# A change to a kernel

A Trainium2 kernel in raw Bass. Each change is traced through the code before it is run; then its result is given, and at the end why.

## The inputs

From the reference program:

~~~python
kernel_name = 'mk_perceiver_d1_seqx_r4_9c0083'
~~~

The reference program's inputs, by name, type and shape:

~~~text
x: float32 [2, 256, 256]
ctx_1024: float32 [2, 4096, 256]
L0_xattn_w_q: float32 [256, 1024]
L0_xattn_w_k: float32 [256, 1024]
L0_xattn_w_v: float32 [256, 1024]
L0_xattn_w_o: float32 [1024, 256]
L0_attn_Wq: float32 [256, 1024]
L0_attn_Wkv: float32 [256, 2048]
L0_attn_Wo: float32 [1024, 256]
L0_attn_pre_proj: float32 [16, 16]
L0_attn_post_proj: float32 [16, 16]
L0_attn_mem_k: float32 [16, 16, 64]
L0_attn_mem_v: float32 [16, 16, 64]
L0_ffn_w_gate: float32 [768, 256]
L0_ffn_w_up: float32 [768, 256]
L0_ffn_w_down: float32 [256, 768]
~~~

## The kernel

This version passes the check below. Parts that the changes do not touch are left out, as marked.

~~~python
from contextlib import ExitStack
import concourse.bass as bass
from concourse import mybir
F32 = mybir.dt.float32
F32R = mybir.dt.float32r
ALU = mybir.AluOpType
ACT = mybir.ActivationFunctionType
X = mybir.AxisListType.X
P = 128
BATCH, SEQ, D = 2, 256, 256
CTX = 4096
HEADS, DH = 16, 64
INNER = HEADS * DH
TOK_TILES = BATCH * SEQ // P
QT = SEQ // P
DC = D // P
# ... lines 17 to 22 left out
    def sbuf(self, name, shape, dtype=F32):
        return self.stack.enter_context(self.nc.sbuf_tensor(name, shape, dtype))
    def psum(self, name, shape, dtype=F32):
        return self.stack.enter_context(self.nc.psum_tensor(name, shape, dtype))
    def sem(self, name):
        return self.stack.enter_context(self.nc.semaphore(name))
# ... lines 29 to 31 left out
NORMALISED = 3 * TOK_TILES
# ... lines 33 to 52 left out
def cross_attention(nc, x, ctx_in, w_q, w_k, w_v, w_o, x_res, ident):
# ... lines 54 to 60 left out
    V_TILES = HALF // STEPS
    A, B = 0, 1
    with ExitStack() as stack:
# ... lines 64 to 76 left out
        xn = prob_sum[:, 0, :].rearrange("p (t d) -> p t d", t=TOK_TILES)
# ... lines 78 to 106 left out
        norm_chain = r.sem("norm_chain")
        inverse_std = r.sem("inverse_std")
        xT_made = r.sem("xT_made")
# ... lines 110 to 140 left out
        y_added = r.sem("y_added")
# ... lines 142 to 189 left out
        def _(sp):
# ... lines 191 to 197 left out
            for b in range(BATCH):
                for n in range(b * LOADS, (b + 1) * LOADS):
                    slot, before = slot_of(n)
# ... lines 201 to 245 left out
        def _(act):
# ... lines 247 to 251 left out
            def copy_v(b, i, parity, j):
                for m, half, for_next in v_pieces(b, i, parity, j):
                    act.wait_ge(v_made, v_before(b, i) + m + 1)
                    src = v_bank(m)[:, :].rearrange("p (t d) -> p t d", t=V_TILES)
# ... lines 256 to 398 left out
        def _(pe):
            mm = pe.matmul
            pe.wait_ge(ident_made, 2)
            def transpose_context(n):
                slot, before = slot_of(n)
# ... lines 404 to 413 left out
            def transpose_x():
                pe.wait_ge(norm_chain, NORMALISED)
                for c in range(DC):
                    for t in range(TOK_TILES):
                        last = pe.transpose(k_ps[c][:, t * P:(t + 1) * P], xn[:, t, c * P:(c + 1) * P], ident[:, :])
                    last.then_inc(xT_made, 1)
# ... lines 420 to 427 left out
            def project_k(it, j):
                passes = passes_of()
# ... lines 430 to 433 left out
            def project_v(it, b, i, parity, j, tiles=None):
                passes = passes_of()
                pieces = v_pieces(b, i, parity, j)
# ... lines 437 to 439 left out
                for (m, half, for_next), t in todo:
                    if t == 0 and m == 0:
                        wait_past(pe, y_added, it)
# ... lines 443 to 499 left out
            def body(it, b, i, parity):
# ... lines 501 to 504 left out
                for j in range(STEPS):
# ... lines 506 to 508 left out
                    if is_first(i):
                        pe.wait_ge(ctx_low, DC * (j + 1 if b == 0 else (b + 1) * LOADS))
# ... lines 511 to 513 left out
                    if j == 2 and is_first(i):
                        pe.wait_ge(ctx_low, DC * (b + 1) * LOADS)
# ... lines 516 to 547 left out
            for b in range(BATCH):
# ... lines 549 to 552 left out
                if b == 0:
                    pe.wait_ge(xT_copied, DC)
# ... lines 555 to 562 left out
SA_STEPS = SEQ // STEP_ROWS
RING = 3
LOW = -3.0e38
PADDED = MEM + SEQ
# ... lines 567 to 569 left out
FF = 768
FC = FF // P
BLOCK = 32
NB = FF * D // P // BLOCK
W_MAX = 2.0 ** 3 - 1.0
ROUND = 1.5 * 2.0 ** 23
TINY = 1e-12
WT_BANKS = FF * D // P // 512
GATE, UP, DOWN = range(3)
W_OPS = 9
W_PARTS = 6
def load_ffn_weight(sp, dst, w, loaded):
    sp.dma_start(dst.rearrange("p (t i) -> p t i", t=w.shape[0] // P),
                 w.rearrange("(t p) i -> p t i", p=P)).then_inc(loaded, 16)
def quantise_weight(dve, part, w, scales, chain, done):
    blocks = [P, NB, BLOCK]
    w = w.rearrange("p (b k) -> p b k", k=BLOCK)
    top, bottom, scale, inverse = (scales[:, n, :] for n in range(4))
    if part == 0:
        dve.tensor_reduce(top, w, X, ALU.max).then_inc(chain, 1)
    elif part == 1:
        dve.tensor_reduce(bottom, w, X, ALU.min).then_inc(chain, 1)
    elif part == 2:
        dve.wait_ge(chain, done + 2)
        dve.scalar_tensor_tensor(top, bottom, -1.0, top, ALU.mult, ALU.max).then_inc(chain, 1)
        dve.wait_ge(chain, done + 3)
        dve.tensor_scalar(scale, top, 1.0 / W_MAX, TINY, ALU.mult, ALU.max).then_inc(chain, 1)
        dve.wait_ge(chain, done + 4)
        dve.reciprocal(inverse, scale).then_inc(chain, 1)
    elif part == 3:
        dve.wait_ge(chain, done + 5)
        dve.tensor_tensor(w, w, inverse.unsqueeze(2).to_broadcast(blocks), ALU.mult).then_inc(chain, 1)
    elif part == 4:
        dve.wait_ge(chain, done + 6)
        dve.tensor_scalar(w, w, ROUND, ROUND, ALU.add, ALU.subtract).then_inc(chain, 1)
        dve.wait_ge(chain, done + 7)
        dve.tensor_scalar(w, w, W_MAX, -W_MAX - 1.0, ALU.min, ALU.max).then_inc(chain, 1)
    else:
        dve.wait_ge(chain, done + 8)
        dve.tensor_tensor(w, w, scale.unsqueeze(2).to_broadcast(blocks), ALU.mult).then_inc(chain, 1)
def transpose_weight(pe, w, row_tiles, k, out, ident):
# ... lines 611 to 617 stand in the diff
        LATE = SEQ - SECOND * STEP_ROWS
        shared = r.sbuf("shared", [P, HEADS * (SEQ + LATE)])
        wq_sb = shared[:, 0:DC * INNER].rearrange("p (c n) -> p c n", c=DC)
# ... lines 621 to 628 stand in the diff
        normed = r.sbuf("normed", [P, PAIRS * SEQ])
        xn = normed[:, 0:TOK_TILES * D].rearrange("p (t d) -> p t d", t=TOK_TILES)
        xnT = r.sbuf("xnT2", [P, DC, BATCH * PADDED + TAIL_ROWS - TAIL])
        xnT_tokens = xnT[:, :, 0:BATCH * PADDED].rearrange("p c (b n) -> p c b n", b=BATCH)[:, :, :, MEM:PADDED]
        outT = normed[:, :].rearrange("p (k i) -> p k i", k=PAIRS)
        stats = r.sbuf("stats2", [P, TOK_TILES, 6])
        moments = r.sbuf("moments2", [P, TOK_TILES, 2])
        power = r.sbuf("power2", [P, TOK_TILES])
        q_sb = r.sbuf("q_sb", [P, PAIRS, BATCH * SEQ])
        kT = r.sbuf("kT", [P, PAIRS, BATCH, KEYS])
        v_sb = r.sbuf("v_sb", [P, TOK_TILES, INNER])
# ... lines 640 to 658 left out
        bank = [r.psum(f"bank{n}", [P, 2, 512]) for n in range(4)]
# ... lines 660 to 662 left out
        hidden_in = r.sem("hidden_in")
        hidden_chain = r.sem("hidden_chain")
        hidden_made = r.sem("hidden_made2")
        hidden_copied = r.sem("hidden_copied2")
        small_in = r.sem("small_in")
        norm_chain = r.sem("norm_chain2")
        inverse_std = r.sem("inverse_std2")
        xT_made = r.sem("xT_made2")
# ... lines 671 to 682 left out
        regrouped = [[r.sem(f"regrouped_{eng}{pair}") for pair in range(PAIRS)] for eng in ("sp", "pool")]
# ... lines 684 to 697 left out
        y_added = r.sem("y_added2")
# ... lines 699 to 702 left out
        def mix_places(n, at, end):
            ring = [bank[2][:, 0, :], bank[2][:, 1, :], bank[3][:, 0, :]][n % RING]
            if end <= 512 // GPS:
                return [ring.rearrange("p (g c) -> p g c", g=GPS)[:, :, at:end]]
            return [ring[:, at:end].unsqueeze(1), bank[3][:, 1, at:end].unsqueeze(1)]
        def mix_group(n, g, keys):
            places = mix_places(n, 0, keys)
            return places[0][:, g, :] if len(places) == 1 else places[g][:, 0, :]
        def places_until(n):
            return n + n // SA_STEPS
        def projection_bank(n):
# ... lines 714 to 719 stand in the diff
            return MEM + (s + 1) * STEP_ROWS
        def regroup(eng, b, t, half):
            if b > 0:
                eng.wait_ge(mix_made, (b - 1) * SA_STEPS + (t + 1) * SA_STEPS // QT)
            for h in range(half, HEADS, 2):
                n = (b * QT + t) * PAIRS + h // 2
                eng.wait_ge(dots_copied[n % 2], n // 2 + 1)
                keys = dot_keys(t)
                eng.dma_start(grouped[h * ROWS:(h + 1) * ROWS, t, :, 0:keys], dots_sb[:, h, 0:keys]
# ... lines 729 to 731 left out
        def _(sp):
            sp.dma_start(wq_sb, w_q.rearrange("(c p) n -> p c n", p=P)).then_inc(wq_in, 16)
            sp.dma_start(wkv_sb, w_kv.rearrange("(c p) n -> p c n", p=P)).then_inc(wkv_in, 16)
            sp.dma_start(proj_sb[:, 0, :], pre_proj).then_inc(small_in, 16)
            sp.dma_start(proj_sb[:, 1, :], post_proj).then_inc(small_in, 16)
# ... lines 737 to 743 stand in the diff
                for t in range(QT):
                    regroup(sp, b, t, 0)
                if b == 0:
                    for eng in range(2):
                        sp.wait_ge(proj_copied[eng], NPROJ // 2)
                    for m in range(BATCH):
                        sp.dma_start(v_sb[0:MEM, m * QT, :].rearrange("m (h d) -> m h d", h=HEADS),
                                     mem_v.rearrange("h m d -> m h d")).then_inc(memv_in, 16)
        @block.gpsimd
        def _(pool):
# ... lines 754 to 765 left out
            for b in range(BATCH):
# ... lines 767 to 769 left out
                for s in range(RING):
                    n = b * SA_STEPS + s
                    if n >= RING:
                        pool.wait_ge(post_made, n - RING + 1)
                    pool.memset(expd[:, n % RING, :, step_keys(s):KEYS], 0.0).then_inc(tail_zero, 1)
# ... lines 775 to 777 left out
        def copy_projection(copy, n):
            kind, m = projections[n]
            src = projection_bank(n)
# ... lines 781 to 790 left out
        def copy_dots(eng, scaled_copy, n):
# ... lines 792 to 794 left out
            eng.wait_ge(dots_made, n + 1)
            if n >= PAIRS:
                for half in range(2):
                    eng.wait_ge(regrouped[half][pair], 16 * (n // PAIRS))
# ... lines 799 to 808 left out
        def _(act):
            def copy(out, src):
                return act.activation(out, src, ACT.Copy)
# ... lines 812 to 817 left out
            def exponentials(n):
                keys = step_keys(n % SA_STEPS)
                act.wait_ge(neg_done, n + 1)
                if n >= RING:
                    act.wait_ge(post_made, n - RING + 1)
                    act.wait_ge(inv_done, n - RING + 1)
                for g in range(GPS):
                    act.activation(expd[:, n % RING, g, 0:keys], mix_group(n, g, keys), ACT.Exp,
                                   bias=neg_top[:, n % RING, g:g + 1], accum_out=total[:, n % RING, g:g + 1]
                                   ).then_inc(exp_done, 1)
            def copy_mixed(n):
                act.wait_ge(post_made, n + 1)
                copy(mixed_place(n, mixed[0]), mixed_source(n, P, 0, 0)).then_inc(mixed_by_act, 1)
# ... lines 831 to 836 left out
                    copy_dots(act, scaled_copy, m - 1)
            if (PAIRS - 1) % 2 == 0:
                copy_dots(act, scaled_copy, PAIRS - 1)
            for n in range(PAIRS, 2 * PAIRS):
                if n % 2 == 0:
# ... lines 842 to 852 stand in the diff
                    if n >= first + 2:
                        copy_mixed(n - 2)
                copy_mixed(first + SA_STEPS - 2)
                copy_mixed(first + SA_STEPS - 1)
                if b < BATCH - 1:
                    copy_scores(b + 1, 0)
                for n in range(b * PAIRS, (b + 1) * PAIRS):
                    act.wait_ge(out_made, n + 1)
                    copy(outT[:, n % PAIRS, :], bank[2 + n % 2][:, 0, 0:SEQ]).then_inc(out_copied, 1)
# ... lines 862 to 864 left out
        def _(dve):
            normalise_rows(dve, x_res, xn, stats, moments, norm_chain, inverse_std)
            dve.wait_ge(padded, 1)
            for c in range(DC):
                dve.wait_ge(xT_made, c + 1)
# ... lines 870 to 877 left out
            for b in range(BATCH):
                dve.tensor_copy(kT[:, :, b, 0:MEM], bank[1][:, 1, 0:P].rearrange("p (k m) -> p k m", m=MEM)
                                ).then_inc(memk_copied, 1)
            dve.wait_ge(kron_chain, 2)
            for n in range(2):
                dve.tensor_tensor(kron[:, n, :, :], rep[:, n, :].unsqueeze(2).to_broadcast([P, HEADS, ROWS]),
                                  same_row[:, :].unsqueeze(1).to_broadcast([P, HEADS, ROWS]), ALU.mult
                                  ).then_inc(kron_chain, 1)
            dve.wait_ge(consts, 3 + GPS * STEP_ROWS)
            dve.tensor_tensor(weighted[:, :], same_row[:, :], columns[:, 0, 0:ROWS], ALU.mult).then_inc(kron_chain, 1)
            dve.wait_ge(kron_chain, 5)
            dve.tensor_reduce(row_of[:, :], weighted[:, :], X, ALU.add).then_inc(kron_chain, 1)
            dve.wait_ge(kron_chain, 6)
# ... lines 891 to 897 stand in the diff
                    copy_projection(dve.tensor_copy, n)
                    m, part = n // 2 // W_PARTS, n // 2 % W_PARTS
                    if m > UP:
                        continue
                    if m > 0 and part == 0:
                        dve.wait_ge(hidden_chain, m * W_OPS)
                    quantise_weight(dve, part, hidden_w[m], w_scales, hidden_chain, m * W_OPS)
            def scaled_copy(out, src):
                return dve.tensor_scalar(out, src, SCALE, None, ALU.mult)
            def maximum(n):
                keys = step_keys(n % SA_STEPS)
                dve.wait_ge(mix_made, n + 1)
                lasts, places = mix_places(n, keys - STEP_ROWS, keys), mix_places(n, 0, keys)
                per = GPS // len(places)
                for m, last in enumerate(lasts):
                    dve.tensor_tensor(last, last, causal[:, m * per:(m + 1) * per, :], ALU.add).then_inc(masked, 1)
                for m, place in enumerate(places):
                    dve.wait_ge(masked, places_until(n) + m + 1)
                    dve.tensor_reduce(top[:, n % RING, m * per:(m + 1) * per], place, X, ALU.max).then_inc(top_done, 1)
                dve.wait_ge(top_done, places_until(n + 1) if len(places) > 1 else places_until(n) + 1)
                if n >= RING:
                    dve.wait_ge(exp_done, GPS * (n - RING + 1))
                dve.tensor_scalar(neg_top[:, n % RING, :], top[:, n % RING, :], -1.0, None, ALU.mult).then_inc(neg_done, 1)
            def invert(n):
                dve.wait_ge(exp_done, GPS * (n + 1))
                dve.reciprocal(inv_total[:, n % RING, :], total[:, n % RING, :]).then_inc(inv_done, 1)
                dve.wait_ge(inv_done, n + 1)
                if n >= RING:
                    dve.wait_ge(post_made, n - RING + 1)
                for g in range(GPS):
                    dve.tensor_scalar(kron_scaled[:, n % RING, g, :], kron[:, 1, :, :], inv_total[:, n % RING, g:g + 1],
                                      None, ALU.mult).then_inc(kron_done, 1)
# ... lines 930 to 953 left out
            for b in range(BATCH):
                first = b * SA_STEPS
                for n in range(first, first + SA_STEPS):
                    maximum(n)
                    if n >= first + 1:
                        invert(n - 1)
                    if n >= first + 2:
                        copy_mixed(n - 2)
                invert(first + SA_STEPS - 1)
                copy_mixed(first + SA_STEPS - 2)
                copy_mixed(first + SA_STEPS - 1)
# ... lines 965 to 970 stand in the diff
                                      ).then_inc(y_added, 1)
        @block.tensor
        def _(pe):
            mm = pe.matmul
            pe.wait_ge(norm_chain, NORMALISED)
            for c in range(DC):
                for t in range(TOK_TILES):
                    last = pe.transpose(bank[0][:, c, t * P:(t + 1) * P], xn[:, t, c * P:(c + 1) * P], ident[:, :])
                last.then_inc(xT_made, 1)
            pe.wait_ge(xT_copied, DC)
# ... lines 981 to 988 left out
            def project(n):
# ... lines 990 to 997 left out
                for c in range(DC):
# ... lines 999 to 1002 left out
                    else:
                        at = INNER + (m % 2) * 512
                        first = m // 2 // QT * PADDED + m // 2 % QT * P
# ... lines 1006 to 1017 left out
            def dots(n):
# ... lines 1019 to 1022 left out
                for half in range(2):
                    tokens = (b * QT + t) * P
# ... lines 1025 to 1028 left out
            def mix(n):
# ... lines 1030 to 1035 left out
                if n >= RING:
                    pe.wait_ge(exp_done, GPS * (n - RING + 1))
# ... lines 1038 to 1042 left out
            def post(n):
                b, s = n // SA_STEPS, n % SA_STEPS
                pe.wait_ge(kron_done, GPS * (n + 1))
                pe.wait_ge(tail_zero, b * RING + min(s + 1, RING))
# ... lines 1047 to 1081 left out
            def dots_of_pair(m):
                for eng in range(2):
                    pe.wait_ge(proj_copied[eng], m + 1)
# ... lines 1085 to 1096 left out
            for eng in range(2):
                pe.wait_ge(proj_copied[eng], NPROJ // 2)
            for m in (GATE, UP):
                pe.wait_ge(hidden_chain, (m + 1) * W_OPS)
                for k in range(4 * WT_BANKS):
                    at = m * WT_BANKS + k // 4
                    if k % 4 == 0 and at >= 4:
                        pe.wait_ge(hidden_copied, at - 3)
                    last = transpose_weight(pe, hidden_w[m], FC, k, hidden_bank(at)[:, k % 4 * P:(k % 4 + 1) * P], ident)
                    if k % 4 == 3:
                        last.then_inc(hidden_made, 1)
            pe.wait_ge(hidden_copied, 2 * WT_BANKS)
            pe.wait_ge(wo_in, 16)
            for b in range(BATCH):
                first = b * SA_STEPS
                for eng in range(2):
# ... lines 1113 to 1121 stand in the diff
                pe.wait_ge(mixed_by_dve, late_steps(first + SA_STEPS))
                pe.wait_ge(memv_in, 16 * BATCH)
                if b < BATCH - 1:
                    all_dots(b + 1, 0)
                for n in range(b * PAIRS, (b + 1) * PAIRS):
                    product_with_v(n)
                if b < BATCH - 1:
                    all_dots(b + 1, 1)
# ... lines 1130 to 1145 stand in the diff
        moments = r.sbuf("moments3", [P, TOK_TILES, 2])
        power = r.sbuf("power3", [P, TOK_TILES])
# ... lines 1148 to 1390 stand in the diff
                    mem_k, mem_v, w_gate, w_up, w_down, out):
    with ExitStack() as stack:
        r = Resources(nc, stack)
# ... lines 1394 to 1403 stand in the diff
_OUTS = [((2, 256, 256), 'float32')]
def kernel(**inputs):
    import numpy as _np
    import concourse.bacc as _bacc
    from concourse import mybir as _mybir
    from concourse.bass_utils import run_bass_kernel_spmd as _run
# ... lines 1410 to 1422 left out
~~~

## The check

Each version is built for the chip and then run in the instruction-level simulator with its race detector on. The run must end, and the outputs must be finite and agree with the reference within bounds. A version can fail by a data race, a semaphore race, a deadlock, NaN or inf, wrong values, a read of memory that it has not written, or a refusal by the build. The simulator fills memory that was never written with NaN and refuses most reads of bytes that still belong to an earlier tile. The race detector takes semaphore waits and drains, with what follows from them, as order. Queue order serves between TensorE's matmuls and transposes, except in the row-tile case below; on another engine it does not order a compute instruction's write after an earlier compute instruction's read, whatever the distance. It also counts as data races, when nothing orders them, two engines on one PSUM bank and 32-partition quadrant, reads included; two matmuls from different row tiles of one tiling mode into one bank and quadrant; and two Pool instructions in which different Q7 cores both read or both write the same 16 partitions, the cores being counted from each operand's start partition. A wait on an engine's compute instruction covers its earlier compute instructions. Most reads of SBUF or PSUM bytes last written under another tensor's name are refused, padding included.

## Change 1, to the kernel above

~~~diff
--- before.py
+++ after.py
@@ -611,7 +611,7 @@
     width = FF * D // P // row_tiles
     c, t = k // row_tiles, k % row_tiles
     return pe.transpose(out, w[:, t * width + c * P:t * width + (c + 1) * P], ident[:, :])
-def self_attention(nc, w_q, w_kv, w_o, pre_proj, post_proj, mem_k, mem_v, w_gate, w_up, hidden_wT,
+def self_attention(nc, w_q, w_kv, w_o, pre_proj, post_proj, mem_k, mem_v, w_gate, w_up, w_down, ffn_wT,
                    x_res, ident):
     with ExitStack() as stack:
         r = Resources(nc, stack)
@@ -621,8 +621,8 @@
         wkv_sb = shared[:, DC * INNER:3 * DC * INNER].rearrange("p (c n) -> p c n", c=DC)
         mixed = [shared[:, 0:HEADS * SEQ].rearrange("p (k i) -> p k i", k=HEADS),
                  shared[:, HEADS * SEQ:].rearrange("p (k i) -> p k i", k=HEADS)]
-        wide = r.sbuf("wide", [P, HEADS * SEQ])
-        hidden_w = [wide[:, n * FF * D // P:(n + 1) * FF * D // P] for n in (GATE, UP)]
+        wide = r.sbuf("wide", [P, 3 * FF * D // P])
+        hidden_w = [wide[:, n * FF * D // P:(n + 1) * FF * D // P] for n in (GATE, UP, DOWN)]
         mixed_tail = r.sbuf("mixed_tail", [BATCH * TAIL_ROWS, HEADS, STEP_ROWS])
         w_scales = r.sbuf("w_scales", [P, 4, NB])
         wo_sb = r.sbuf("wo_sb", [P, PAIRS, D])
@@ -714,6 +714,8 @@
             return bank[2 + n % 4 // 2][:, n % 2, :]
         def hidden_bank(n):
             return bank[2 + n // 2 % 2][:, n % 2, :]
+        def down_bank(n):
+            return bank[n % WT_BANKS // 2][:, n % WT_BANKS % 2, :]
         def dot_keys(t):
             return MEM + (t + 1) * P
         def step_keys(s):
@@ -737,7 +739,7 @@
             for pair in range(PAIRS):
                 sp.dma_start(memk_sb[pair * MEM:(pair + 1) * MEM, :, :],
                              mem_k[2 * pair:2 * pair + 2].rearrange("h m d -> m h d")).then_inc(small_in, 16)
-            for n, w in ((GATE, w_gate), (UP, w_up)):
+            for n, w in ((GATE, w_gate), (UP, w_up), (DOWN, w_down)):
                 load_ffn_weight(sp, hidden_w[n], w, hidden_in)
             sp.dma_start(wo_sb[:, :, :], w_o.rearrange("(c p) n -> p c n", p=P)).then_inc(wo_in, 16)
             for b in range(BATCH):
@@ -842,11 +844,16 @@
                     copy_dots(act, scaled_copy, n)
                     copy_projections(NQK + n - PAIRS - 0, NQK + n - PAIRS + 2 - 0)
             copy_projections(NQK + PAIRS, NPROJ)
+            def copy_weight(n, src):
+                act.wait_ge(hidden_made, n + 1)
+                copy(ffn_wT[:, n // WT_BANKS, n % WT_BANKS * 512:(n % WT_BANKS + 1) * 512], src
+                     ).then_inc(hidden_copied, 1)
             for n in range(2 * WT_BANKS):
-                act.wait_ge(hidden_made, n + 1)
-                copy(hidden_wT[:, n // WT_BANKS, n % WT_BANKS * 512:(n % WT_BANKS + 1) * 512], hidden_bank(n)
-                     ).then_inc(hidden_copied, 1)
+                copy_weight(n, hidden_bank(n))
             for b in range(BATCH):
+                if b > 0:
+                    for n in range(2 * WT_BANKS, 3 * WT_BANKS):
+                        copy_weight(n, down_bank(n))
                 first = b * SA_STEPS
                 for n in range(first, first + SA_STEPS):
                     exponentials(n)
@@ -891,7 +898,7 @@
             dve.tensor_scalar(causal[:, :, :], columns[:, :, :], row_of[:, 0:1], LOW, ALU.is_gt, ALU.mult
                               ).then_inc(kron_chain, 1)
             dve.wait_ge(kron_chain, 7)
-            dve.wait_ge(hidden_in, 32)
+            dve.wait_ge(hidden_in, 48)
             def copy_projections(first, end):
                 for n in range(first + 1, end, 2):
                     dve.wait_ge(proj_made, n + 1)
@@ -965,6 +972,11 @@
                 if b < BATCH - 1:
                     for t in range(QT):
                         copy_scores(b + 1, t)
+                if b == 0:
+                    for part in range(W_PARTS):
+                        if part == 0:
+                            dve.wait_ge(hidden_chain, DOWN * W_OPS)
+                        quantise_weight(dve, part, hidden_w[DOWN], w_scales, hidden_chain, DOWN * W_OPS)
                 for n in range(b * QT, (b + 1) * QT):
                     dve.wait_ge(y_made, n + 1)
                     dve.tensor_tensor(x_res[:, n, :], x_res[:, n, :], bank[2 + n % 2][:, 1, 0:D], ALU.add
@@ -1113,9 +1125,17 @@
                     pe.wait_ge(dots_copied[eng], (b + 1) * QT * PAIRS // 2)
                 if b > 0:
                     pe.wait_ge(y_added, b * QT)
+                    pe.wait_ge(hidden_chain, 3 * W_OPS)
+                    for k in range(4 * WT_BANKS):
+                        out = down_bank(k // 4)[:, k % 4 * P:(k % 4 + 1) * P]
+                        last = transpose_weight(pe, hidden_w[DOWN], DC, k, out, ident)
+                        if k % 4 == 3:
+                            last.then_inc(hidden_made, 1)
                 for n in range(first, first + SA_STEPS + RING - 1):
                     if n < first + SA_STEPS:
                         mix(n)
+                    if n == first + RING - 1 and b > 0:
+                        pe.wait_ge(hidden_copied, 3 * WT_BANKS)
                     if n >= first + RING - 1:
                         post(n - RING + 1)
                 pe.wait_ge(mixed_by_act, first + SA_STEPS)
@@ -1130,16 +1150,13 @@
                 pe.wait_ge(out_copied, (b + 1) * PAIRS)
                 for n in range(b * QT, (b + 1) * QT):
                     output(n)
-def gated_ffn(nc, w_down, hidden_wT, x_res, out, ident):
+def gated_ffn(nc, ffn_wT, x_res, out, ident):
     A_MAX = 2.0 ** 15 - 1.0
     U_STEPS = 65536.0
     N = BATCH * SEQ
-    TOP, BOTH, SCL, INV = FC, FC + 1, FC + 2, FC + 3
+    TOP, BOTH, SCL, INV, PRE = FC, FC + 1, FC + 2, FC + 3, FC + 4
     with ExitStack() as stack:
         r = Resources(nc, stack)
-        w_down_sb = r.sbuf("w_down_sb", [P, FF * D // P])
-        w_scales = r.sbuf("w_scales3", [P, 4, NB])
-        downT = r.sbuf("downT", [P, FC, D])
         xn = r.sbuf("xn3", [P, TOK_TILES, D])
         xqT = r.sbuf("xqT", [P, DC, N])
         stats = r.sbuf("stats3", [P, TOK_TILES, 6])
@@ -1148,243 +1165,258 @@
         gate = r.sbuf("gate", [P, FC, N])
         up = r.sbuf("up", [P, FC, N])
         sig = r.sbuf("sig", [P, FC, N])
-        magnitude = r.sbuf("magnitude", [P, 4, N])
-        limits = r.sbuf("limits", [P, 5, FC + 4])
-        round_bias = r.sbuf("round_bias", [P, 1])
+        limits = r.sbuf("limits", [P, 5, FC + 5])
+        moves = r.sbuf("moves", [P, 2])
+        warm = r.sbuf("warm", [P, 3])
         bank = [r.psum(f"ffn_bank{n}", [P, 512]) for n in range(8)]
-        w_in = r.sem("w_in3")
+        downT = ffn_wT[:, DOWN, :].rearrange("p (c d) -> p c d", c=FC)
         norm_chain = r.sem("norm_chain3")
         inverse_std = r.sem("inverse_std3")
-        w_chain = r.sem("w_chain")
-        magnitude_made = r.sem("magnitude_made")
-        magnitude_read = r.sem("magnitude_read")
+        warmed = r.sem("warmed")
+        moves_set = r.sem("moves_set")
+        xT_made = r.sem("xT_made3")
+        peak_read = r.sem("peak_read")
         top_found = r.sem("top_found")
         peak = r.sem("peak")
         scaled = r.sem("scaled")
-        q_chain = r.sem("q_chain")
-        up_chain = r.sem("up_chain")
-        bias_ready = r.sem("bias_ready")
-        first_pass = r.sem("first_pass")
-        sig_scaled = r.sem("sig_scaled")
-        xqT_made = r.sem("xqT_made")
-        xqT_copied = r.sem("xqT_copied")
-        wT_made = r.sem("wT_made")
-        wT_copied = r.sem("wT_copied")
+        x_moved = r.sem("x_moved")
+        x_chain = r.sem("x_chain")
         hidden_made = r.sem("hidden_made")
         hidden_copied = r.sem("hidden_copied")
+        gate_moved = r.sem("gate_moved")
+        gate_chain = r.sem("gate_chain")
         sig_made = r.sem("sig_made")
         sig_chain = r.sem("sig_chain")
-        multiplied = r.sem("multiplied")
+        up_moved = r.sem("up_moved")
+        up_held = r.sem("up_held")
+        up_back = r.sem("up_back")
+        gated = r.sem("gated")
+        gated_moved = r.sem("gated_moved")
+        gated_chain = r.sem("gated_chain")
+        product = r.sem("product")
+        product_moved = r.sem("product_moved")
+        product_chain = r.sem("product_chain")
         y_made = r.sem("y_made3")
         y_added = r.sem("y_added3")
         stored = r.sem("stored")
         INPUT, GATES, UPS, GATED, PRODUCT = range(5)
-        CHUNKS = [TOK_TILES * D // 512, FC, FC, FC, FC]
+        CHUNKS = [1, FC, FC, FC, FC]
         BEFORE = [sum(CHUNKS[:n]) for n in range(6)]
-        PIECES = [1, 3, 0, 3, TOK_TILES]
-        PASSES = 3
-        def order(which):
-            n = PIECES[which]
-            if which in (INPUT, GATES, UPS):
-                return [(m, k) for m in range(PASSES) for k in range(n)]
-            rest = [(m, k) for k in range(1, n) for m, k in ((1, k), (2, k - 1)) if k > 0]
-            return [(0, 0), (1, 0), (2, 0)] + rest + [(2, n - 1)]
-        ROUNDED = [sum(len(order(m)) for m in range(n + 1)) for n in range(5)]
-        def pass_count(which, m, k):
-            return ROUNDED[which] - len(order(which)) + order(which).index((m, k)) + 1
+        SCALES = [2, 2, 2, 3, 3]
+        SCALED = [sum(SCALES[:n + 1]) for n in range(5)]
         thirds = [slice(k * FC // 3, (k + 1) * FC // 3) for k in range(3)]
-        def round_pass(eng, which, m, t):
-            inverse, scale = limits[:, which, INV:INV + 1], limits[:, which, SCL:SCL + 1]
-            one, two, op_one, op_two = ((inverse, ROUND, ALU.mult, ALU.add),
-                                        (ROUND, A_MAX, ALU.subtract, ALU.min),
-                                        (-A_MAX - 1.0, scale, ALU.max, ALU.mult))[m]
-            return eng.tensor_scalar(t, t, one, two, op_one, op_two)
-        def pieces(which):
-            if which == INPUT:
-                return [xn[:, :, :].rearrange("p t d -> p (t d)")]
-            if which == PRODUCT:
-                return [sig[:, :, t * P:(t + 1) * P] for t in range(TOK_TILES)]
-            tensor = {GATES: gate, UPS: up, GATED: sig}[which]
-            return [tensor[:, piece, :] for piece in thirds]
+        tokens = [slice(t * P, (t + 1) * P) for t in range(TOK_TILES)]
         def hidden_bank(n):
             return bank[n % 6]
+        def scale_of(which):
+            return limits[:, which, SCL:SCL + 1]
+        def inverse_of(which):
+            return limits[:, which, INV:INV + 1]
         block = stack.enter_context(nc.Block())
         @block.sync
         def _(sp):
-            load_ffn_weight(sp, w_down_sb[:, :], w_down, w_in)
             for t in range(TOK_TILES):
                 sp.wait_ge(y_added, t + 1)
                 sp.dma_start(out.rearrange("b (t p) d -> p (b t) d", p=P)[:, t, :], x_res[:, t, :]).then_inc(stored, 16)
             sp.wait_ge(stored, 16 * TOK_TILES)
         @block.gpsimd
         def _(pool):
-            pool.memset(round_bias[:, :], ROUND).then_inc(bias_ready, 1)
             invert_std(pool, moments, power, norm_chain, inverse_std)
+            pool.memset(moves[:, 0:1], ROUND).then_inc(moves_set, 1)
+            pool.memset(moves[:, 1:2], -ROUND).then_inc(moves_set, 1)
             for n in range(5):
                 pool.wait_ge(top_found, n + 1)
                 pool.partition_all_reduce(limits[:, n, BOTH:BOTH + 1], limits[:, n, TOP:TOP + 1], P,
                                           bass.bass_isa.ReduceOp.max).then_inc(peak, 1)
-                if n == UPS:
-                    pool.wait_ge(hidden_copied, 2 * FC)
-                    pool.wait_ge(scaled, 2 * UPS + 2)
-                    round_pass(pool, UPS, 0, up[:, :, :].rearrange("p c n -> p (c n)")).then_inc(up_chain, 1)
-                    pool.wait_ge(up_chain, 1)
         @block.scalar
         def _(act):
-            def magnitudes(which, c, src):
-                n = BEFORE[which] + c
-                if n >= 4:
-                    act.wait_ge(magnitude_read, n - 3)
-                act.activation(magnitude[:, n % 4, :], src, ACT.Abs).then_inc(magnitude_made, 1)
-            act.wait_ge(norm_chain, NORMALISED)
-            xflat = xn[:, :, :].rearrange("p t d -> p (t d)")
-            for c in range(CHUNKS[INPUT]):
-                magnitudes(INPUT, c, xflat[:, c * 512:(c + 1) * 512])
-            for which, place in ((GATES, gate), (UPS, up)):
-                for c in range(FC):
-                    n = (which - GATES) * FC + c
-                    act.wait_ge(hidden_made, n + 1)
-                    act.activation(place[:, c, :], hidden_bank(n)[:, :], ACT.Copy).then_inc(hidden_copied, 1)
-                    magnitudes(which, c, hidden_bank(n)[:, :])
-                    if which == UPS and c >= FC - len(thirds):
-                        k = c - FC + len(thirds)
-                        act.wait_ge(q_chain, pass_count(GATES, 2, k))
-                        act.activation(sig[:, thirds[k], :], gate[:, thirds[k], :], ACT.Sigmoid).then_inc(sig_made, 1)
-                    if which == UPS and c % 2 == 1:
-                        n = c // 2
-                        act.wait_ge(wT_made, n + 1)
-                        act.activation(downT[:, 2 * n:2 * n + 2, :].rearrange("p c d -> p (c d)"),
-                                       bank[6 + n % 2][:, :], ACT.Copy).then_inc(wT_copied, 1)
-            act.wait_ge(bias_ready, 1)
+            def move(which, t, src):
+                return act.activation(t, src, ACT.Identity, bias=moves[:, 0:1], scale=inverse_of(which))
+            def copy_hidden(n, place):
+                act.wait_ge(hidden_made, n + 1)
+                act.activation(place, hidden_bank(n)[:, :], ACT.Copy).then_inc(hidden_copied, 1)
+            act.wait_ge(moves_set, 2)
+            act.activation(warm[:, 2:3], moves[:, 0:1], ACT.Sigmoid).then_inc(warmed, 1)
+            act.wait_ge(scaled, SCALED[INPUT])
+            act.wait_ge(xT_made, DC)
+            move(INPUT, xqT[:, 1, :], bank[7][:, :]).then_inc(x_moved, 1)
+            for c in range(FC):
+                copy_hidden(c, gate[:, c, :])
+            copy_hidden(FC, up[:, 0, :])
+            act.wait_ge(scaled, SCALED[GATES])
+            act.wait_ge(hidden_copied, FC)
+            for k in (1, 2):
+                move(GATES, gate[:, thirds[k], :], gate[:, thirds[k], :]).then_inc(gate_moved, 1)
+                copy_hidden(FC + k, up[:, k, :])
             for k, piece in enumerate(thirds):
-                act.wait_ge(sig_made, k + 1)
-                act.activation(sig[:, piece, :], sig[:, piece, :], ACT.Identity, bias=round_bias[:, 0:1],
-                               scale=U_STEPS).then_inc(sig_scaled, 1)
-            for which in (GATED, PRODUCT):
-                for c in range(FC):
-                    act.wait_ge(multiplied, (which - GATED) * FC + c + 1)
-                    magnitudes(which, c, sig[:, c, :])
-                act.wait_ge(scaled, 2 * which + 2)
-                for t in pieces(which)[1:]:
-                    act.activation(t, t, ACT.Identity, bias=round_bias[:, 0:1], scale=limits[:, which, INV:INV + 1]
-                                   ).then_inc(first_pass, 1)
+                act.wait_ge(gate_chain, 3 if k == 0 else 3 + 2 * k)
+                act.activation(sig[:, piece, :], gate[:, piece, :], ACT.Sigmoid).then_inc(sig_made, 1)
+                copy_hidden(FC + 3 + k, up[:, 3 + k, :])
+            act.wait_ge(scaled, SCALED[UPS])
+            act.wait_ge(hidden_copied, 2 * FC)
+            for piece in thirds:
+                move(UPS, up[:, piece, :], up[:, piece, :]).then_inc(up_moved, 1)
+            for k, piece in enumerate(thirds):
+                act.wait_ge(up_held, k + 1)
+                act.activation(up[:, piece, :], up[:, piece, :], ACT.Identity, bias=moves[:, 1:2]).then_inc(up_back, 1)
+            act.wait_ge(scaled, SCALED[GATED])
+            for piece in thirds[1:]:
+                move(GATED, sig[:, piece, :], sig[:, piece, :]).then_inc(gated_moved, 1)
+            act.wait_ge(scaled, SCALED[PRODUCT])
+            for piece in tokens[1:]:
+                move(PRODUCT, sig[:, :, piece], sig[:, :, piece]).then_inc(product_moved, 1)
         @block.vector
         def _(dve):
-            def maximum(which, c):
-                n = BEFORE[which] + c
-                dve.wait_ge(magnitude_made, n + 1)
-                dve.tensor_reduce(limits[:, which, c:c + 1], magnitude[:, n % 4, :], X, ALU.max
-                                  ).then_inc(magnitude_read, 1)
-            def find_scale(which):
+            def move(which, t, src):
+                return dve.tensor_scalar(t, src, inverse_of(which), ROUND, ALU.mult, ALU.add)
+            def hold(t):
+                return dve.tensor_scalar(t, t, ROUND + A_MAX, ROUND - A_MAX - 1.0, ALU.min, ALU.max)
+            def back(which, t):
+                return dve.tensor_scalar(t, t, ROUND, scale_of(which), ALU.subtract, ALU.mult)
+            def largest(which, c, src):
+                dve.tensor_reduce(limits[:, which, c:c + 1], src, X, ALU.max, apply_absolute_value=True
+                                  ).then_inc(peak_read, 1)
+            def find_top(which):
                 a = limits[:, which, :]
-                dve.wait_ge(magnitude_read, BEFORE[which + 1])
+                dve.wait_ge(peak_read, BEFORE[which + 1])
                 dve.tensor_reduce(a[:, TOP:TOP + 1], a[:, 0:CHUNKS[which]], X, ALU.max).then_inc(top_found, 1)
+            def find_scale(which, unit=1.0, pre=None):
+                a = limits[:, which, :]
+                done = SCALED[which] - SCALES[which]
                 dve.wait_ge(peak, which + 1)
-                dve.tensor_scalar(a[:, SCL:SCL + 1], a[:, BOTH:BOTH + 1], 1.0 / A_MAX, TINY, ALU.mult, ALU.max
-                                  ).then_inc(scaled, 1)
-                dve.wait_ge(scaled, 2 * which + 1)
+                dve.tensor_scalar(a[:, SCL:SCL + 1], a[:, BOTH:BOTH + 1], 1.0 / A_MAX if pre is None else pre,
+                                  TINY * unit, ALU.mult, ALU.max).then_inc(scaled, 1)
+                dve.wait_ge(scaled, done + 1)
                 dve.reciprocal(a[:, INV:INV + 1], a[:, SCL:SCL + 1]).then_inc(scaled, 1)
-                dve.wait_ge(scaled, 2 * which + 2)
-            def round_pieces(which):
-                for m, k in order(which):
-                    if m == 1 and k > 0 and which in (GATED, PRODUCT):
-                        before = PIECES[GATED] - 1 if which == PRODUCT else 0
-                        dve.wait_ge(first_pass, before + k)
-                    elif m > 0:
-                        dve.wait_ge(q_chain, pass_count(which, m - 1, k))
-                    round_pass(dve, which, m, pieces(which)[k]).then_inc(q_chain, 1)
-            def multiply(which, factor):
-                for c in range(FC):
-                    dve.tensor_tensor(sig[:, c, :], sig[:, c, :], factor[:, c, :], ALU.mult).then_inc(multiplied, 1)
-                    if c >= 2:
-                        maximum(which, c - 2)
-                maximum(which, FC - 2)
-                maximum(which, FC - 1)
+                dve.wait_ge(scaled, done + 2)
             normalise_rows(dve, x_res, xn, stats, moments, norm_chain, inverse_std)
-            for c in range(CHUNKS[INPUT]):
-                maximum(INPUT, c)
             dve.wait_ge(norm_chain, NORMALISED)
+            largest(INPUT, 0, xn[:, :, :].rearrange("p t d -> p (t d)"))
+            find_top(INPUT)
             find_scale(INPUT)
-            round_pieces(INPUT)
+            dve.wait_ge(xT_made, DC)
+            move(INPUT, xqT[:, 0, :], bank[6][:, :]).then_inc(x_chain, 1)
+            dve.wait_ge(x_chain, 1)
+            hold(xqT[:, 0, :]).then_inc(x_chain, 1)
+            dve.wait_ge(x_moved, 1)
+            hold(xqT[:, 1, :]).then_inc(x_chain, 1)
             for c in range(DC):
-                dve.wait_ge(xqT_made, c + 1)
-                dve.tensor_copy(xqT[:, c, :], bank[6 + c][:, :]).then_inc(xqT_copied, 1)
-            dve.wait_ge(w_in, 16)
-            for part in range(W_PARTS // 2):
-                quantise_weight(dve, part, w_down_sb[:, :], w_scales, w_chain, 0)
+                dve.wait_ge(x_chain, 2 + c)
+                back(INPUT, xqT[:, c, :]).then_inc(x_chain, 1)
             for c in range(FC):
-                maximum(GATES, c)
-                if c < W_PARTS // 2:
-                    quantise_weight(dve, W_PARTS // 2 + c, w_down_sb[:, :], w_scales, w_chain, 0)
-            dve.wait_ge(hidden_copied, FC)
+                dve.wait_ge(hidden_made, c + 1)
+                largest(GATES, c, hidden_bank(c)[:, :])
+            find_top(GATES)
             find_scale(GATES)
-            round_pieces(GATES)
+            for k, piece in enumerate(thirds):
+                t = gate[:, piece, :]
+                if k == 0:
+                    dve.wait_ge(hidden_copied, FC // 3)
+                    move(GATES, t, t).then_inc(gate_chain, 1)
+                    dve.wait_ge(gate_chain, 1)
+                else:
+                    dve.wait_ge(gate_moved, k)
+                hold(t).then_inc(gate_chain, 1)
+                dve.wait_ge(gate_chain, 2 + 2 * k)
+                back(GATES, t).then_inc(gate_chain, 1)
+                dve.wait_ge(hidden_made, FC + k + 1)
+                largest(UPS, k, hidden_bank(FC + k)[:, :])
+            for k, piece in enumerate(thirds):
+                t = sig[:, piece, :]
+                if k < 2:
+                    dve.wait_ge(hidden_made, FC + 4 + k)
+                    largest(UPS, 3 + k, hidden_bank(FC + 3 + k)[:, :])
+                if k == 2:
+                    dve.wait_ge(hidden_made, 2 * FC)
+                    largest(UPS, FC - 1, hidden_bank(2 * FC - 1)[:, :])
+                    find_top(UPS)
+                dve.wait_ge(sig_made, k + 1)
+                dve.tensor_scalar(t, t, U_STEPS, ROUND, ALU.mult, ALU.add).then_inc(sig_chain, 1)
+                dve.wait_ge(sig_chain, 2 * k + 1)
+                dve.tensor_scalar(t, t, ROUND + U_STEPS - 1.0, ROUND, ALU.min, ALU.max).then_inc(sig_chain, 1)
+            find_scale(UPS)
+            dve.wait_ge(sig_chain, 2 * len(thirds))
+            dve.wait_ge(gate_chain, 3 + 2 * (len(thirds) - 1))
             for c in range(FC):
-                maximum(UPS, c)
-            find_scale(UPS)
-            passes = ((ROUND, U_STEPS - 1.0, ALU.subtract, ALU.min),
-                      (0.0, 1.0 / U_STEPS, ALU.max, ALU.mult))
-            for m, (one, two, op_one, op_two) in enumerate(passes):
-                for k, piece in enumerate(thirds):
-                    if m == 0:
-                        dve.wait_ge(sig_scaled, k + 1)
-                    else:
-                        dve.wait_ge(sig_chain, k + 1)
-                    t = sig[:, piece, :]
-                    dve.tensor_scalar(t, t, one, two, op_one, op_two).then_inc(sig_chain, 1)
-            for m in (1, 2):
-                for k, piece in enumerate(thirds):
-                    dve.wait_ge(up_chain, 1 if m == 1 else 2 + k)
-                    round_pass(dve, UPS, m, up[:, piece, :]).then_inc(up_chain, 1)
-            dve.wait_ge(sig_chain, 2 * len(thirds))
-            dve.wait_ge(q_chain, ROUNDED[GATES])
-            multiply(GATED, gate)
-            dve.wait_ge(multiplied, FC)
-            find_scale(GATED)
-            round_pieces(GATED)
-            dve.wait_ge(q_chain, ROUNDED[GATED])
-            dve.wait_ge(up_chain, 1 + 2 * len(thirds))
-            multiply(PRODUCT, up)
-            dve.wait_ge(multiplied, 2 * FC)
-            find_scale(PRODUCT)
-            round_pieces(PRODUCT)
+                dve.scalar_tensor_tensor(sig[:, c, :], sig[:, c, :], ROUND, gate[:, c, :], ALU.subtract, ALU.mult
+                                         ).then_inc(gated, 1)
+                if c >= 1:
+                    dve.wait_ge(gated, c)
+                    largest(GATED, c - 1, sig[:, c - 1, :])
+            dve.wait_ge(gated, FC)
+            largest(GATED, FC - 1, sig[:, FC - 1, :])
+            find_top(GATED)
+            for k, piece in enumerate(thirds):
+                dve.wait_ge(up_moved, k + 1)
+                hold(up[:, piece, :]).then_inc(up_held, 1)
+            find_scale(GATED, unit=U_STEPS)
+            for k, piece in enumerate(thirds):
+                t = sig[:, piece, :]
+                if k == 0:
+                    move(GATED, t, t).then_inc(gated_chain, 1)
+                    dve.wait_ge(gated_chain, 1)
+                else:
+                    dve.wait_ge(gated_moved, k)
+                hold(t).then_inc(gated_chain, 1)
+                if k == 0:
+                    dve.scalar_tensor_tensor(limits[:, PRODUCT, PRE:PRE + 1], scale_of(GATED), 1.0 / (U_STEPS * A_MAX),
+                                             scale_of(UPS), ALU.mult, ALU.mult).then_inc(scaled, 1)
+            dve.wait_ge(gated_chain, 1 + len(thirds))
+            for c in range(FC):
+                if c % 2 == 0:
+                    dve.wait_ge(up_back, c // 2 + 1)
+                dve.scalar_tensor_tensor(sig[:, c, :], sig[:, c, :], ROUND, up[:, c, :], ALU.subtract, ALU.mult
+                                         ).then_inc(product, 1)
+                if c >= 1:
+                    dve.wait_ge(product, c)
+                    largest(PRODUCT, c - 1, sig[:, c - 1, :])
+            dve.wait_ge(product, FC)
+            largest(PRODUCT, FC - 1, sig[:, FC - 1, :])
+            find_top(PRODUCT)
+            dve.wait_ge(scaled, SCALED[GATED])
+            pre = limits[:, PRODUCT, PRE:PRE + 1]
+            find_scale(PRODUCT, pre=pre)
+            dve.tensor_scalar(inverse_of(PRODUCT), inverse_of(PRODUCT), pre, A_MAX, ALU.mult, ALU.mult
+                              ).then_inc(scaled, 1)
+            dve.wait_ge(scaled, SCALED[PRODUCT])
+            for k, piece in enumerate(tokens):
+                t = sig[:, :, piece]
+                if k == 0:
+                    move(PRODUCT, t, t).then_inc(product_chain, 1)
+                    dve.wait_ge(product_chain, 1)
+                else:
+                    dve.wait_ge(product_moved, k)
+                hold(t).then_inc(product_chain, 1)
+                dve.wait_ge(product_chain, 2 + 2 * k)
+                dve.tensor_scalar(t, t, ROUND, None, ALU.subtract).then_inc(product_chain, 1)
             for t in range(TOK_TILES):
                 dve.wait_ge(y_made, t + 1)
-                dve.tensor_tensor(x_res[:, t, :], x_res[:, t, :], bank[t][:, 0:D], ALU.add).then_inc(y_added, 1)
+                dve.scalar_tensor_tensor(x_res[:, t, :], bank[t][:, 0:D], scale_of(PRODUCT), x_res[:, t, :],
+                                         ALU.mult, ALU.add).then_inc(y_added, 1)
         @block.tensor
         def _(pe):
             mm = pe.matmul
-            pe.wait_ge(q_chain, ROUNDED[INPUT])
+            pe.wait_ge(norm_chain, NORMALISED)
             for c in range(DC):
                 for t in range(TOK_TILES):
                     last = pe.transpose(bank[6 + c][:, t * P:(t + 1) * P], xn[:, t, c * P:(c + 1) * P], ident[:, :])
-                last.then_inc(xqT_made, 1)
-            pe.wait_ge(xqT_copied, DC)
+                last.then_inc(xT_made, 1)
+            pe.wait_ge(x_chain, 3 + DC)
             for n in range(2 * FC):
                 if n >= 6:
                     pe.wait_ge(hidden_copied, n - 5)
-                    pe.wait_ge(magnitude_made, BEFORE[GATES] + n - 5)
-                w = hidden_wT[:, n // FC, :].rearrange("p (c f) -> p c f", c=DC)
+                    pe.wait_ge(peak_read, BEFORE[GATES] + n - 5)
+                w = ffn_wT[:, n // FC, :].rearrange("p (c f) -> p c f", c=DC)
                 for c in range(DC):
                     last = mm(hidden_bank(n)[:, :], w[:, c, n % FC * P:(n % FC + 1) * P], xqT[:, c, :],
                               start=(c == 0), stop=(c == DC - 1))
                 last.then_inc(hidden_made, 1)
-                if n >= FC and n % 2 == 1:
-                    at = (n - FC) // 2
-                    pe.wait_ge(w_chain, W_OPS)
-                    if at >= 2:
-                        pe.wait_ge(wT_copied, at - 1)
-                    for k in range(4):
-                        last = transpose_weight(pe, w_down_sb[:, :], DC, at * 4 + k,
-                                                bank[6 + at % 2][:, k * P:(k + 1) * P], ident)
-                    last.then_inc(wT_made, 1)
-            pe.wait_ge(wT_copied, WT_BANKS)
             pe.wait_ge(hidden_copied, 2 * FC)
-            pe.wait_ge(magnitude_made, BEFORE[GATED])
+            pe.wait_ge(peak_read, BEFORE[GATED])
             for t in range(TOK_TILES):
-                pe.wait_ge(q_chain, pass_count(PRODUCT, 2, t))
+                pe.wait_ge(product_chain, 3 + 2 * t)
                 for c in range(FC):
-                    last = mm(bank[t][:, 0:D], sig[:, c, t * P:(t + 1) * P], downT[:, c, :],
+                    last = mm(bank[t][:, 0:D], sig[:, c, tokens[t]], downT[:, c, :],
                               start=(c == 0), stop=(c == FC - 1))
                 last.then_inc(y_made, 1)
 def perceiver_layer(nc, x, ctx_1024, x_w_q, x_w_k, x_w_v, x_w_o, a_w_q, a_w_kv, a_w_o, pre_proj, post_proj,
@@ -1394,10 +1426,10 @@
         ident = r.sbuf("ident", [P, P])
         x_res = r.sbuf("x_res", [P, TOK_TILES, D])
         cross_attention(nc, x, ctx_1024, x_w_q, x_w_k, x_w_v, x_w_o, x_res, ident)
-        hidden_wT = r.sbuf("hidden_wT", [P, 2, FF * D // P])
-        self_attention(nc, a_w_q, a_w_kv, a_w_o, pre_proj, post_proj, mem_k, mem_v, w_gate, w_up, hidden_wT,
+        ffn_wT = r.sbuf("ffn_wT", [P, 3, FF * D // P])
+        self_attention(nc, a_w_q, a_w_kv, a_w_o, pre_proj, post_proj, mem_k, mem_v, w_gate, w_up, w_down, ffn_wT,
                        x_res, ident)
-        gated_ffn(nc, w_down, hidden_wT, x_res, out, ident)
+        gated_ffn(nc, ffn_wT, x_res, out, ident)
 _INS = ['x', 'ctx_1024', 'L0_xattn_w_q', 'L0_xattn_w_k', 'L0_xattn_w_v', 'L0_xattn_w_o', 'L0_attn_Wq',
         'L0_attn_Wkv', 'L0_attn_Wo', 'L0_attn_pre_proj', 'L0_attn_post_proj', 'L0_attn_mem_k', 'L0_attn_mem_v',
         'L0_ffn_w_gate', 'L0_ffn_w_up', 'L0_ffn_w_down']
~~~

### Trace

**1. The hunks.**
- `self_attention` takes `w_down, ffn_wT`.
- `wide` grows from 4096 to 4608 floats per partition, and `hidden_w` gains DOWN.
- `down_bank(n)` is new, over `bank[0]` and `bank[1]`.
- SP loads three weights on `hidden_in`; the DVE wait goes from 32 to 48.
- ACT gets `copy_weight`, with n = 6..8 at b = 1.
- DVE quantises DOWN at b = 0, before `y_added`.
- PE transposes DOWN at b = 1 and waits `hidden_copied` before the first `post` of b = 1.
- `gated_ffn` is rewritten: no `magnitude` buffer, `limits` with 11 columns, `moves`, `warm`, new semaphores, and absolute maxima read by DVE directly from `xn`, `sig` or PSUM.
- `perceiver_layer` allocates `ffn_wT` as [P, 3, 1536].

**2. Weight load and count.** Three DMAs each add 16 to `hidden_in`. The only threshold shown is 48, the full total, so no partial sum of several DMAs can pass it. DOWN occupies floats 3072..4607 of `wide`, exactly its end. `transpose_weight(pe, hidden_w[DOWN], DC, k, ...)` has width 768, c = k // 2, t = k % 2. The removed code used the same arguments, so k = 0 takes column 0, k = 1 column 768, k = 11 column 768 + 640. Results land in c-d order, which `downT` views as "p (c d)". The layout agrees.

Whether another view of `wide` exists in lines 640 to 658 is not shown.

**3. `hidden_chain`.** The parts give 1 + 1 + 3 + 1 + 2 + 1 = 9 increments. DOWN starts at done = 18, behind `dve.wait_ge(hidden_chain, DOWN * W_OPS)`, which covers the reuse of `w_scales` after UP. Part 2 waits for 20, 21 and 22, part 3 for 23, part 4 for 24 and 25, part 5 for 26, and the end is 27. PE waits `3 * W_OPS` = 27. Closed.

**4. Banks for DOWN.** `WT_BANKS` = 3. PE's k // 4 = 0, 1, 2 goes to bank[0] half 0, bank[0] half 1 and bank[1] half 0. ACT's n = 6, 7, 8 gives n % 3 = 0, 1, 2, the same places. `hidden_made` goes from 6 to 7, 8, 9, and ACT waits n + 1 = 7, 8, 9. Could earlier readers of those banks still be busy? PE has passed `dots_copied` for b + 1 on both engines and, at the end of b = 0, `mixed_by_act` and `mixed_by_dve`. The `mix` places printed are in bank[2] and bank[3]. The next user appears to be `post`, gated by `pe.wait_ge(hidden_copied, 3 * WT_BANKS)` at n = first + 2. The bank expressions in `dots` and `post` are left out, but the printed waits fit them.

**5. Deadlock at b = 1.** DVE finishes quantisation at b = 0 without needing PE, then waits `y_made`, which PE gives at the end of its own b = 0. PE next waits `y_added` 2 and `hidden_chain` 27, both reachable. It issues all twelve transposes with no wait on a copy, then `mix(16)`, `mix(17)` and `mix(18)`, whose `exp_done` thresholds are met within b = 0's exponentials. ACT copies three weights before `exponentials(16)` and needs only PE. The cycle question closes here.

**6. Space.** Growth is 2048 bytes for `wide` and 6144 for `ffn_wT`. The whole of self attention cannot be summed, since several allocations are unprinted. The FFN's own tensors are three of 12288 bytes and a few of 4096 or less, and give no trouble.

**7. FFN input part.** Pool writes both columns of `moves`; ACT waits `moves_set` 2 before reading. DVE reads `xn` after `norm_chain`, writes limits column 0, and `find_top` waits `peak_read` 1. Pool waits `top_found` 1 and gives `peak` 1; the scale then takes two increments, `SCALED[INPUT]` = 2. DVE reads `bank[6]` and ACT reads `bank[7]`, both after `xT_made` 2. These are different banks. `x_chain` counts move 1, holds 2 and 3, backs 4 and 5. PE waits 3 + DC = 5. Sound.

**8. Hidden banks in the GATES loop.** For n = 0 PE writes `bank[0]` and raises `hidden_made` to 1. ACT then runs `act.wait_ge(hidden_made, n + 1)` and `act.activation(place, hidden_bank(n)[:, :], ACT.Copy)`. DVE runs `dve.wait_ge(hidden_made, c + 1)` and `largest(GATES, c, hidden_bank(c)[:, :])`.

Does anything order those two reads of `bank[0]`, partitions 0 to 127? ACT's preceding waits are `moves_set` 2, `scaled` 2, `xT_made` 2 and `hidden_made` 1. None follows DVE's `largest(GATES, 0)`, whose increment is `peak_read`. ACT never waits on `peak_read`. On the other side DVE waits `x_moved` and `x_chain`, both earlier than the copy; `hidden_copied` is first awaited by DVE in the GATES rounding, after all six maxima. So neither read is before the other in any chain.

The same holds for n = 1 to 5. A middle trip, n = 3: both wait only for `hidden_made` 4 and read `bank[3]`. In the removed code ACT read the bank twice itself, and DVE read SBUF `magnitude`; removing that buffer also removed `magnitude_made`, which had kept DVE out of these banks.

The Trainium skill's PSUM page says any two of TensorE, ScalarE and VectorE on one bank and quadrant at once raise `PSUM_COLLISION`, a ScalarE read with a VectorE read included, with wrong data in the readers. The check counts it too, reads included.

**9. UPS.** For n = 6, `copy_hidden(FC, up[:, 0, :])` comes before ACT's wait for `SCALED[GATES]`, and DVE's `largest(UPS, 0, ...)` waits `hidden_copied` 2, the first third of gate only, plus `hidden_made` 7. That pair in `bank[0]` is unordered too. PE's refill is right: it waits both `hidden_copied` n - 5 and `peak_read` 1 + n - 5, so only the two readers conflict with each other.

**10. The remainder.** `gate_chain` runs 3, 5, 7; ACT's thresholds 3, 5, 7 agree. `sig_chain` ends at 6. `scaled` totals 2, 4, 6, 9, 12; the PRE operation supplies GATED's third increment, and `find_scale(PRODUCT)` starts from 9. PE's `product_chain` 3 + 2t matches move, hold, back, then two per piece. The new `scalar_tensor_tensor` calls have at most one PSUM tensor input. Only the acceptance of `apply_absolute_value` by the builder cannot be read here.

**11. Weighing.** The self-attention additions hold on the printed lines, and the FFN counts and scaling close. Step 8 stands on every schedule, because no wait connects ACT's copy and DVE's maximum on one PSUM bank and quadrant. A space or builder refusal is only possible. The forecast is a data race, on `ffn_bank0` first.

Verdict before the run: it fails with a data race (chance of passing: 5 in 100).

### Result

The version failed with a data race.

~~~text
PsumBankConflict: PSUM bank conflict (core 0): Activation READ(ffn_bank0) and the earlier DVE READ(ffn_bank0) both use PSUM bank 0, partitions 0-31, and nothing orders them: the earlier instruction is DVE instruction #1167 and engine Activation is only synchronized with DVE instructions through #1166.
Prior Instruction I-10506 : DVE TensorReduce wait:S[hidden_made]>=1 out=[dt.float32@limits_set+11:[[55, 128], [1, 1]]] in=[dt.float32@ffn_bank0_set:[[512, 128], [1, 512]]] op=AluOpType.max axis=AxisListType.X apply_absolute_value=True  update:S[peak_read]++1
Current Instruction I-10419 : ACT Activation wait:S[hidden_made]>=1 out=[dt.float32@gate_set:[[3072, 128], [1, 512]]] in=[dt.float32@ffn_bank0_set:[[512, 128], [1, 512]], 0, 1, 0] func=ActivationFunctionType.Copy  update:S[hidden_copied]++1
~~~

## Trying a fix

Steps 8 and 9 found this fault. The message is their `ffn_bank0` case at n = 0: the ACT Copy (I-10419) and the DVE TensorReduce (I-10506) each wait only for `hidden_made` 1, and ACT is synchronised through DVE #1166, one short of #1167.

~~~diff
--- before.py
+++ after.py
@@ -1234,4 +1234,5 @@
                 return act.activation(t, src, ACT.Identity, bias=moves[:, 0:1], scale=inverse_of(which))
             def copy_hidden(n, place):
+                act.wait_ge(peak_read, BEFORE[GATES] + n + 1)
                 act.wait_ge(hidden_made, n + 1)
                 act.activation(place, hidden_bank(n)[:, :], ACT.Copy).then_inc(hidden_copied, 1)
~~~

Copy n now follows DVE's maximum n: thresholds run 2 to 13, one per bank filling, and cover UPS too. The new risk is a cycle. UPS maxima 1 and 2 need `gate_moved` 1 and 2, issued before copies 7 and 8; maxima 4 and 5 follow `sig_made` 1 and 2, issued before copies 9 and 10. No cycle appears. A later race or wrong values could still be hidden. Chance of passing: 87 in 100.

The patched version passed the check.

The run confirms that one wait before each ACT copy ends the race and brings no deadlock; the patched version was not run on a chip. The patch cures the fault. It gives up the overlap of the two reads of one bank filling, and keeps the maxima on PSUM. It also holds ACT's queue at each copy until DVE reaches that maximum: copy 6, and the GATES moves behind it, now follow DVE's rounding of the first third of `gate`. Waiting for `hidden_copied` before each of DVE's hidden maxima is another place to mend. No run tested the UPS side alone.

## Why change 1 failed

The rule that decides is that two engines' accesses to one PSUM bank and 32-partition quadrant need an order, two reads included. It comes from the check's text and from the Trainium skill's PSUM page. Before the change ACT alone read the hidden results in these banks, and DVE took its maxima from SBUF.

A chip would be exposed too: that page measured overlapping ScalarE and VectorE reads raising the error and mostly returning wrong data. Whether these two overlap in time on a chip is not run.

The trace in hindsight. Step 8 decided it, and step 9 holds for the UPS maxima by the printed waits, though the message does not name them. One clause of step 8 is wrong: `magnitude_made` did not keep DVE out of these banks. It ordered DVE's maximum after ACT's write of `magnitude`, and DVE's maxima stayed off the banks because they read that SBUF buffer. Steps 3, 7 and 10 recount correctly. Step 5's `mix(16)` to `mix(18)` take 16 steps per batch, but `STEP_ROWS` is not printed. Steps 2, 4 and 6 leave other views of `wide`, the unprinted bank users and the space total open. The run settles that the build accepts the space and `apply_absolute_value`; the patched version keeps the self-attention additions, and the simulator found no fault in them.

To carry over. When a change moves a reduction from an SBUF copy to the PSUM bank itself, check that waits order it against every other engine's access to that bank and quadrant; two reads released by the same semaphore value are a common sign that none does. Reads by two engines on one bank and quadrant need an order between them, even though neither writes.
